# A change to a kernel

A Trainium2 kernel in raw Bass. Each change is traced through the code before it is run; then its result is given, and at the end why.

## The inputs

From the reference program:

~~~python
kernel_name = 'mk_flamingo_gated_d1_seqx_r8_9073a9'
~~~

The reference program's inputs, by name, type and shape:

~~~text
x: float32 [32, 64, 512]
ctx_4096: float32 [32, 64, 512]
g_xattn: float32 [1]
g_ffn: float32 [1]
L0_xattn_Wq: float32 [4096, 512]
L0_xattn_Wk: float32 [1024, 512]
L0_xattn_Wv: float32 [1024, 512]
L0_xattn_Wd: float32 [512, 4096]
L0_ffn_gate_w: float32 [1792, 512]
L0_ffn_gate_su: float32 [1792, 4]
L0_ffn_gate_sv: float32 [4, 512]
L0_ffn_up_w: float32 [1792, 512]
L0_ffn_up_su: float32 [1792, 4]
L0_ffn_up_sv: float32 [4, 512]
L0_ffn_down_w: float32 [512, 1792]
L0_ffn_down_su: float32 [512, 4]
L0_ffn_down_sv: float32 [4, 1792]
~~~

## The kernel

This version passes the check below. Parts that the changes do not touch are left out, as marked.

~~~python
from contextlib import ExitStack
import concourse.bass as bass
from concourse import mybir
F32 = mybir.dt.float32
F32R = mybir.dt.float32r
ALU = mybir.AluOpType
ACT = mybir.ActivationFunctionType
AX = mybir.AxisListType
P = 128
B, S, D = 32, 64, 512
T = B * S
TT = T // P
KC = D // P
HKV, G, DK = 8, 4, 128
C = 256
NCH = T // C
CB = C // S
CT = C // P
NU = HKV * NCH
I = 1792
NJ = I // P
NP = 3 * NJ
R = 4
SCALE = float(DK) ** -0.5
MASKED = -3.0e38
EPS = 1e-5
NB = 2
BT = T // (2 * NB)
NHP = HKV * G // 2
NQ = NB * NHP
NF = NB * NJ
def bass_flamingo_gated_block(nc, x, ctx_t, g_xattn, g_ffn, w1, wq, wd, wf, sf_l, sf_r, out):
    with ExitStack() as es:
        flamingo(nc, es, x, ctx_t, g_xattn, g_ffn, w1, wq, wd, wf, sf_l, sf_r, out)
def flamingo(nc, es, x, ctx_t, g_xattn, g_ffn, w1, wq, wd, wf, sf_l, sf_r, out):
    base = 16512
    def at(kib, name, shape, dt=F32):
        return nc.alloc_sbuf_tensor_at(name, shape, dt, offset=base + int(kib * 1024))
    def sem(name):
        return es.enter_context(nc.semaphore(name))
    def f32(ap):
        return ap.bitcast(F32)
    kd = nc.dram_tensor("k_scratch", [HKV, NCH, P, C], F32).ap()
    vd = nc.dram_tensor("v_scratch", [HKV, NCH, P, CT, DK], F32).ap()
    qd = nc.dram_tensor("q_scratch", [HKV, NCH, P, 2, CB, 2, S], F32).ap()
    ed = nc.dram_tensor("ffn_eff_scratch", [NP, P, D], F32).ap()
# ... lines 47 to 64 left out
    w1_raw = at(23, "w1_raw", [P, 2 * KC * 2, 512])
    wk_hi = at(79, "wk_hi", [P, HKV, KC, DK], F32R)
    wk_lo = at(95, "wk_lo", [P, HKV, KC, DK], F32R)
    c_hi = [at(111, "c_hi0", [P, KC, C], F32R), at(115, "c_hi1", [P, KC, C], F32R)]
    c_lo = [at(119, "c_lo0", [P, KC, C], F32R), at(123, "c_lo1", [P, KC, C], F32R)]
    k_st = at(127, "k_st", [P, HKV, C])
    wv_hi = at(163, "wv_hi", [P, 2, KC, 512], F32R)
    wv_lo = at(179, "wv_lo", [P, 2, KC, 512], F32R)
    v_st = at(195, "v_st", [P, 2, 4, CT, DK])
    c_raw = at(203, "c_raw", [P, KC, C])
    wq_raw = [at(135, "wq_raw0", [P, 2, D]), at(139, "wq_raw1", [P, 2, D])]
    ws = [at(143, "ws0", [P, 4, 2, DK]), at(201, "ws1", [P, 4, 2, DK])]
    wa_hi = [at(147, "wa_hi0", [P, 7, 2, DK], F32R), at(163, "wa_hi1", [P, 7, 2, DK], F32R)]
    wa_lo = [at(154, "wa_lo0", [P, 7, 2, DK], F32R), at(170, "wa_lo1", [P, 7, 2, DK], F32R)]
    q_st = [at(177, "q_st0", [P, 4, CB, 2, S]), at(185, "q_st1", [P, 4, CB, 2, S])]
    s1 = at(193, "s1", [P, BT])
    s5 = at(195, "s5", [P, BT])
    t1 = at(197, "t1", [P, BT])
    t2 = at(199, "t2", [P, BT])
    er_raw = [at(7, "er_raw0", [P, D]), at(205, "er_raw1", [P, D])]
    el_raw = [at(9, "el_raw0", [P, P]), at(207, "el_raw1", [P, P])]
# ... lines 86 to 90 left out
    X = at(23, "X", [P, TT, D])
# ... lines 92 to 118 left out
    bank = [es.enter_context(nc.psum_tensor(f"bank{i}", [P, 512], F32)) for i in range(8)]
# ... lines 120 to 122 left out
    d_ko = [sem(f"d_ko{n}") for n in range(4)]
# ... lines 124 to 141 left out
    a_xt, a_xhi, a_wa, a_s1, a_s5, a_c11 = (sem("a_xt"), sem("a_xhi"), sem("a_wa"), sem("a_s1"), sem("a_s5"),
                                            sem("a_c11"))
    a_lr, a_wd, a_exp, a_pt, a_o, a_xt2 = (sem("a_lr"), sem("a_wd"), sem("a_exp"), sem("a_pt"), sem("a_o"),
                                           sem("a_xt2"))
# ... lines 146 to 150 left out
    v_lr, v_e = sem("v_lr"), sem("v_e")
# ... lines 152 to 156 left out
    E_KV = NP - NQ
    E_FROM = NCH - E_KV // 2
    STATS = {3 * n: 4 + n for n in range(4)}
    APPLY = {3 * n + 1: 4 + n for n in range(4)}
    COLUMNS = {3 * n + 2: 4 + n for n in range(4)}
    X_HI = {3 * n + 3: 4 + n for n in range(4)}
    X_LO = {3 * n + 4: 4 + n for n in range(4)}
    WD_FIRST = range(24, 28)
    def wq_pair(q):
        n = q % NHP
        return n // 2, n % 2
    NWD = NU // 4
    def second(u):
        return u % (NU // 2) // 4, 4 * (u // (NU // 2)) + u % 4
    def last_unit(m):
        return NU // 2 * (m // 4) + NU // 2 - 4 + m % 4
    WD_STEP = {4 * k + 2 + n: (k + 1, (2 * n, 2 * n + 1)) for k in range(NWD - 1) for n in range(2)}
    ROWS1 = {36 + 6 * m: m for m in range(4)}
    COLUMNS1, SUMS1, HI1, LO1 = ({i + n: m for i, m in ROWS1.items()} for n in range(2, 6))
    ROWS2 = {0: 4, 2: 5, 4: 6, 7: 7}
    COLUMNS2 = {i + 2: m for i, m in ROWS2.items()}
    F_FIRST = NU - 3
    def d_buffer(n):
        return 0 if n % 2 == 0 else 1 if n < 9 else 2
    def ffn_tile(n, k):
        return 2 * (4 * (n // NJ) + k % 4) + k // 4
    block = es.enter_context(nc.Block())
    @block.sync
    def _(sp):
        def load_c(c):
            sp.wait_ge(a_chi, c)
            sp.wait_ge(c_split, c)
            sp.dma_start(c_raw[:, :, :], ctx_t[c]).then_inc(d_c, 16)
        def store_k(c):
            for n in range(4):
                sp.wait_ge(a_k, 4 * c + n + 1)
                sp.dma_start(kd[:, c].rearrange("h p t -> p h t")[:, 2 * n:2 * n + 2, :],
                             k_st[:, 2 * n:2 * n + 2, :]).then_inc(d_ko[n], 16)
        def store_v(c):
            for n in range(2):
                if n and c >= E_FROM:
                    load_lr(2 * (c - E_FROM) + 2)
                sp.wait_ge(v_v, 4 * c + 2 * n + 2)
                sp.dma_start(vd[:, c].rearrange("h p t d -> p h (t d)")[:, 4 * n:4 * n + 4, :],
                             v_st[:, n, :, :, :].rearrange("p h t d -> p h (t d)")).then_inc(d_vo[n], 16)
        def load_w1(part):
            i, j = W1_PARTS[part]
            sp.dma_start(w1_raw[:, i:j, :], w1[i:j].rearrange("n p d -> p n d")).then_inc(d_w1[part], 16)
        def load_x(m):
            if m:
                sp.wait_ge(p_xt, 2 * m)
            sp.dma_start(x_st[:, :, :], x[2 * m:2 * m + 2].rearrange("n p d -> p n d")).then_inc(d_x, 16)
        def load_wq(q):
            g, ep = wq_pair(q)
            if q >= 2:
                sp.wait_ge(g_wa, 3 * (q - 1))
            sp.dma_start(wq_raw[q % 2][:, :, :],
                         wq[g][:, ep * 2 * D:(ep + 1) * 2 * D].rearrange("p (e d) -> p e d", e=2)
                         ).then_inc(d_wq[q % 2], 16)
        def load_lr(m):
            if m:
                sp.wait_ge(v_lr, 3 * m)
            if m == E_KV:
                sp.wait_ge(a_chi, NCH)
                sp.wait_ge(c_split, NCH)
            sp.dma_start(el_raw[m >= E_KV][:, :], sf_l[m]).then_inc(d_lr, 16)
            sp.dma_start(er_raw[m >= E_KV][:, :], sf_r[m]).then_inc(d_lr, 16)
        def load_e(m):
            if m:
                sp.wait_ge(v_e, m)
            sp.dma_start(e_raw[:, :], wf[m]).then_inc(d_e, 16)
        def store_e(m):
            sp.wait_ge(v_e, m + 1)
            sp.dma_start(ed[m], e_eff[:, :]).then_inc(d_eo, 16)
        def store_q(q):
# ... lines 232 to 238 left out
        def load_wd(k):
            if k:
                sp.wait_ge(g_wd, 4 * k)
            sp.dma_start(wd_raw[:, :, :], wd[k % HKV].rearrange("p (e d) -> p e d", e=G)).then_inc(d_wd, 16)
# ... lines 243 to 252 left out
        def load_v(u):
            g, c = second(u)
            if u >= 2:
                sp.wait_ge(p_o, u - 1)
            sp.dma_start(v_sb[u % 2][:, :, :], vd[g, c]).then_inc(d_v[u % 2], 16)
# ... lines 258 to 301 left out
        for q in range(NQ):
# ... lines 303 to 312 left out
            if q == NHP + 5:
                sp.wait_ge(v_xlo, 8)
                for n in range(4):
                    sp.wait_ge(d_ko[n], 16 * NCH)
                for n in range(2):
                    sp.wait_ge(d_vo[n], 16 * NCH)
                for u in range(2):
                    load_q_k(u)
                    load_v(u)
        def load_f(n):
            j = n % NJ
            if n:
                sp.wait_ge(g_fw, 3 * n)
            sp.dma_start(f_raw[:, :, :], ed[3 * j:3 * j + 2].rearrange("n p d -> p n d")).then_inc(d_f, 16)
        def load_down(n):
            if n:
                sp.wait_ge(g_dn, n)
            sp.dma_start(dn_raw[:, :], ed[3 * (n % NJ) + 2]).then_inc(d_dn, 16)
        for i in range(NU):
# ... lines 332 to 337 left out
            if i == NU - 8:
                sp.wait_ge(d_eo, 16 * NP)
                for n in range(2):
                    sp.wait_ge(d_qo[n], 16 * NQ // 2)
                load_f(0)
                load_down(0)
# ... lines 344 to 357 left out
    def _(pe):
        def three_pass(to, pairs, start=True, stop=True, onto=False):
            n = 0
            for (ah, al), (bh, bl) in pairs:
                for a, b in ((ah, bh), (ah, bl), (al, bh)):
                    last = pe.matmul(to, a, b, start=(start and n == 0), stop=(stop and n == 3 * len(pairs) - 1),
                                     skip_group_check=onto)
                    n += 1
            return last
        def keys(c):
            p = c % 2
            if c:
                pe.wait_ge(a_chi, c + 1)
                pe.wait_ge(c_split, c + 1)
            for h in range(HKV):
                to = bank[(h // 2) % 2][:, (h % 2) * C:(h % 2 + 1) * C]
                if c == 0:
                    pe.wait_ge(v_wk, h + 1)
                if h % 2 == 0 and not (c == 0 and h < 4):
                    pe.wait_ge(a_k, 4 * c + h // 2 - 1)
                pairs = [((wk_hi[:, h, k, :], wk_lo[:, h, k, :]), (c_hi[p][:, k, :], c_lo[p][:, k, :]))
                         for k in range(KC)]
                if c == 0 and h == 0:
                    pe.wait_ge(v_c0, 1)
                    three_pass(to, pairs[:2], stop=False)
                    pe.wait_ge(c_split, 1)
                    last = three_pass(to, pairs[2:], start=False)
                else:
                    last = three_pass(to, pairs)
                if h % 2:
                    last.then_inc(p_k, 1)
        def values(c):
            p = c % 2
            for n in range(4):
# ... lines 392 to 396 left out
                three_pass(bank[2 + t][:, :],
                           [((c_hi[p][:, k, t * P:(t + 1) * P], c_lo[p][:, k, t * P:(t + 1) * P]),
                             (wv_hi[:, half, k, :], wv_lo[:, half, k, :])) for k in range(KC)]).then_inc(p_v, 1)
                if n == 2 and c >= E_FROM:
                    effective(2 * (c - E_FROM) + 1)
        def columns(m):
            for p in range(2):
                pe.wait_ge(v_xn, 2 * m + p + 1)
                if m:
                    pe.wait_ge(a_xt, 2 * m + p - 1)
                for k in range(KC):
                    last = pe.transpose(bank[4 + p][:, k * P:(k + 1) * P], x_st[:, p, k * P:(k + 1) * P], ident[:, :])
                last.then_inc(p_xt, 1)
        def effective(m):
            pe.wait_ge(v_lr, 3 * (m + 1))
            pe.wait_ge(a_lr, 2 * (m + 1))
            if m:
                pe.wait_ge(v_e, m)
            pe.matmul(bank[7][:, :], el[:, :], er[:, :], start=True, stop=True).then_inc(p_e, 1)
        pe.wait_ge(g_const, 6)
        keys(0)
        keys(1)
        values(0)
        values(1)
        for c in range(2, NCH):
            keys(c)
            if c >= E_FROM:
                effective(2 * (c - E_FROM))
            if 3 <= c <= 6:
                columns(c - 3)
            values(c)
        def product(q, n, to, a, b, onto=False):
            blk, p = q // NHP, q % 2
            three_pass(bank[to][:, :],
                       [((wa_hi[p][:, a, k, :], wa_lo[p][:, a, k, :]),
                         (xc_hi[blk][:, b, k, :], xc_lo[blk][:, b, k, :])) for k in range(2)],
                       start=not onto, onto=onto).then_inc(p_p[n], 1)
        def quad(q):
            pe.wait_ge(a_wa, 3 * (q + 1))
            pe.wait_ge(g_wa, 3 * (q + 1))
            pe.wait_ge(a_xhi, 4 * (q // NHP + 1))
            pe.wait_ge(v_xlo, 4 * (q // NHP + 1))
            if q:
                pe.wait_ge(a_c11, q)
            else:
                pe.wait_ge(a_k, 4 * NCH)
                pe.wait_ge(v_v, 4 * NCH)
            product(q, 1, 0, 0, 0)
            if q:
                pe.wait_ge(v_t2, q)
            product(q, 6, 1, 4, 4)
            if q:
                pe.wait_ge(v_c12, q)
            product(q, 5, 2, 3, 3)
            if q:
                pe.wait_ge(v_c21, q)
            product(q, 4, 3, 2, 6)
            pe.wait_ge(a_s1, q + 1)
            product(q, 2, 0, 1, 1, onto=True)
            pe.wait_ge(v_t1, q + 1)
            product(q, 7, 1, 5, 5, onto=True)
            effective(E_KV + q)
            pe.wait_ge(a_s5, q + 1)
            product(q, 3, 2, 6, 2, onto=True)
            if q in APPLY:
                columns(APPLY[q])
        def scores(u):
            pe.wait_ge(d_q[u % 2], 16 * (u // 2 + 1))
            pe.wait_ge(d_k[u % 2], 16 * (u // 2 + 1))
            if u:
                pe.wait_ge(v_add, u)
            for cb in range(CB):
                for ep in range(2):
                    n = 4 * (cb // 2) + 2 * ep + cb % 2
                    last = pe.matmul(bank[6][:, n * S:(n + 1) * S],
                                     q_sb[u % 2][:, ep, cb, :, :].rearrange("p e s -> p (e s)"),
                                     k_sb[u % 2][:, cb * S:(cb + 1) * S], start=True, stop=True)
            last.then_inc(p_s, 1)
        def prob_transposes(u):
            pe.wait_ge(v_p, u + 1)
            if u:
                pe.wait_ge(a_pt, u)
            else:
                pe.wait_ge(v_e, NP)
            for t in range(CT):
                for ep in range(2):
                    last = pe.transpose(bank[7][:, (2 * t + ep) * P:(2 * t + ep + 1) * P],
                                        prob[:, 4 * t + 2 * ep:4 * t + 2 * ep + 2, :].rearrange("p b k -> p (b k)"),
                                        ident[:, :])
            last.then_inc(p_pt, 1)
        def weighted_values(u):
            pe.wait_ge(a_pt, u + 1)
            pe.wait_ge(d_v[u % 2], 16 * (u // 2 + 1))
            if u:
                pe.wait_ge(v_o, 2 * u)
            else:
                pe.wait_ge(a_xt, 16)
            for t in range(CT):
                for b in range(2):
                    rows = slice(b * S, (b + 1) * S)
                    last = pe.matmul(bank[4 + b][:, t * 256:(t + 1) * 256], v_sb[u % 2][rows, t, :],
                                     pt[rows, t, :], start=True, stop=True)
            last.then_inc(p_o, 1)
        def output(u, t):
            par, ob = (u // 4) % 2, u % 2
            if t == 0:
                pe.wait_ge(a_o, 2 * u + 2)
                pe.wait_ge(v_o, 2 * u + 2)
                pe.wait_ge(g_wd, 4 * (u // 4) + 4)
                pe.wait_ge(a_wd, 4 * (u // 4) + 4)
            if u:
                pe.wait_ge(v_y, 2 * u + t - 1)
            else:
                pe.wait_ge(a_c11, NQ)
                pe.wait_ge(v_t2, NQ)
            three_pass(bank[t if u < NU - 1 else 4 + t][:, :],
                       [((o_hi[ob][:, e, t * P:(t + 1) * P], o_lo[ob][:, e, t * P:(t + 1) * P]),
                         (wd_hi[par][:, e, :], wd_lo[par][:, e, :])) for e in range(G)]).then_inc(p_y, 1)
        def columns2(m, banks):
            for p in range(2):
                pe.wait_ge(g_xn, 2 * m + p + 1)
                for k in range(KC):
                    last = pe.transpose(bank[banks[p]][:, k * P:(k + 1) * P], xn2[:, p, k * P:(k + 1) * P], ident[:, :])
                last.then_inc(p_xt2, 1)
        for q in range(NQ - 1):
            quad(q)
        scores(0)
        quad(NQ - 1)
        for i in range(1, NU + 1):
            if i >= 2:
                output(i - 2, 0)
            if i <= NU:
                prob_transposes(i - 1)
            if i < NU:
                scores(i)
            if i in COLUMNS1:
                if COLUMNS1[i] == 0:
                    pe.wait_ge(v_c12, NQ)
                    pe.wait_ge(v_c21, NQ)
                else:
                    pe.wait_ge(a_xt2, 2 * COLUMNS1[i])
                columns2(COLUMNS1[i], (2, 3))
            if i <= NU:
                weighted_values(i - 1)
            if i >= 2:
                output(i - 2, 1)
        def ffn_product(n, number, to, a, b, onto=False):
            blk = n // NJ
            lo = x2_lo_last[:, :, 0] if blk == 1 and b == 6 else x2_lo[blk][:, :, b]
            three_pass(bank[to][:, :].rearrange("p (s t) -> p s t", s=4),
                       [((wf_hi[:, a, k, :], wf_lo[:, a, k, :]), (x2_hi[blk][:, :, b, k, :], lo[:, :, k, :]))
                        for k in range(2)], start=not onto, onto=onto).then_inc(p_f[number], 1)
        def gate_up(n):
            if n % NJ == 0:
                pe.wait_ge(a_x2hi, 4 * (n // NJ + 1))
                pe.wait_ge(v_x2lo, 4 if n == 0 else 12)
            pe.wait_ge(a_fw, 3 * n + 1)
            pe.wait_ge(g_fw, 3 * n + 1)
            if n:
                pe.wait_ge(v_d, 2 * n - 1)
            else:
                pe.wait_ge(v_y, 2 * (NU - 1))
            ffn_product(n, 1, 0, 0, 0)
            pe.wait_ge(a_fw, 3 * n + 3)
# ... lines 561 to 581 left out
        def down(n):
# ... lines 583 to 586 left out
            if n + 1 in COLUMNS2:
                pe.wait_ge(a_xt2, 2 * COLUMNS2[n + 1] + 2)
            for k in range(8):
                half, cols = k // 4, slice(k % 4 * P, (k % 4 + 1) * P)
                if 8 * n + k >= 4:
                    pe.wait_ge(v_yf, 8 * n + k - 3)
                elif k < 2:
                    pe.wait_ge(v_y, 2 * NU)
                else:
                    pe.wait_ge(v_add if k == 2 else a_pt, NU)
                to = bank[4 + k % 4][:, :]
                pe.matmul(to, d_hi[b][:, half, cols], dn_hi[:, :], start=True, stop=False)
# ... lines 599 to 610 left out
    def _(a):
        def chi(c):
            a.wait_ge(d_c, 16 * (c + 1))
            if c >= 2:
                a.wait_ge(p_v, 4 * (c - 1))
            a.activation(c_hi[c % 2][:, :, :], c_raw[:, :, :], ACT.Copy).then_inc(a_chi, 1)
        def keys_out(c):
            for n in range(4):
                a.wait_ge(p_k, 4 * c + n + 1)
                if c:
                    a.wait_ge(d_ko[n], 16 * c)
                if n == 2 and c >= E_FROM:
                    lr_hi(2 * (c - E_FROM))
                a.activation(k_st[:, 2 * n:2 * n + 2, :], bank[n % 2][:, :].rearrange("p (h t) -> p h t", h=2),
                             ACT.Copy).then_inc(a_k, 1)
        def x_columns(m):
            a.wait_ge(p_xt, 2 * m + 1)
            if m:
                a.wait_ge(v_xlo, m)
            a.activation(xb[:, 1:3, :, :], bank[4][:, :].rearrange("p (n k t) -> p n k t", n=2, k=2),
                         ACT.Copy).then_inc(a_xt, 1)
            a.wait_ge(p_xt, 2 * m + 2)
            a.activation(xb[:, 0:4:3, :, :], bank[5][:, :].rearrange("p (n k t) -> p n k t", n=2, k=2),
                         ACT.Copy).then_inc(a_xt, 1)
        def x_hi(m):
            blk, s = m // 4, m % 4
# ... lines 637 to 639 left out
            if m == 4:
                a.wait_ge(p_k, 4 * NCH)
                a.wait_ge(p_v, 4 * NCH)
            a.activation(xc_hi[blk][:, :, :, s * P:(s + 1) * P].rearrange("p n k t -> p (n k) t"),
                         xb[:, 1:8, :, :].rearrange("p n k t -> p (n k) t"), ACT.Copy).then_inc(a_xhi, 1)
        def left_hi(q):
            p = q % 2
            a.wait_ge(d_wq[p], 16 * (q // 2 + 1))
            if q >= 2:
                a.wait_ge(p_p[3], q - 1)
            if q == 1:
                a.wait_ge(p_v, 4 * NCH)
            a.activation(wa_hi[p][:, 0:2, :, :].rearrange("p n k d -> p (n k d)"), wq_raw[p][:, 0, :],
                         ACT.Copy).then_inc(a_wa, 1)
            a.activation(wa_hi[p][:, 2, :, :].rearrange("p k d -> p (k d)"), wq_raw[p][:, 1, D // 2:],
                         ACT.Copy).then_inc(a_wa, 1)
            a.wait_ge(g_s, 4 * (q + 1))
            a.activation(wa_hi[p][:, 3:7, :, :], ws[p][:, :, :, :], ACT.Copy).then_inc(a_wa, 1)
        def lr_hi(m):
            a.wait_ge(d_lr, 32 * (m + 1))
            if m:
                a.wait_ge(p_e, m)
            a.activation(el[:, :], el_raw[m >= E_KV][:, :], ACT.Copy).then_inc(a_lr, 1)
            a.activation(er[:, :], er_raw[m >= E_KV][:, :], ACT.Copy).then_inc(a_lr, 1)
        def quad(q):
            if q + 1 < NQ:
                left_hi(q + 1)
            a.wait_ge(p_p[1], q + 1)
            if q:
                a.wait_ge(v_t2, q)
            a.activation(s1[:, :], bank[0][:, :], ACT.Copy).then_inc(a_s1, 1)
            lr_hi(E_KV + q)
            a.wait_ge(p_p[5], q + 1)
            if q:
                a.wait_ge(v_c22, q)
            else:
                for n in range(2):
                    a.wait_ge(d_vo[n], 16 * NCH)
            a.activation(s5[:, :], bank[2][:, :], ACT.Copy).then_inc(a_s5, 1)
            if q in COLUMNS:
                x_columns(COLUMNS[q])
            a.wait_ge(p_p[2], q + 1)
            if q >= 2:
                a.wait_ge(d_qo[q % 2], 16 * (q // 2))
            a.activation(q_st[q % 2][:, :, 0:2, 0, :], bank[0][:, :].rearrange("p (n c s) -> p n c s", n=4, c=2),
                         ACT.Copy).then_inc(a_c11, 1)
            if q in X_HI:
                x_hi(X_HI[q])
        def output_hi(k, e):
            if e == 0:
                a.wait_ge(d_wd, 16 * (k + 1))
                if k >= 2:
                    a.wait_ge(p_y, 8 * (k - 1))
                if k == 1:
                    a.wait_ge(p_p[3], NQ)
                    a.wait_ge(v_e, NP)
            a.activation(wd_hi[k % 2][:, e, :], wd_raw[:, e, :], ACT.Copy).then_inc(a_wd, 1)
        def exponentials(u):
            a.wait_ge(v_sub, u + 1)
            a.activation(prob[:, :, :], prob[:, :, :], ACT.Exp, scale=SCALE).then_inc(a_exp, 1)
        def probs_out(u):
            a.wait_ge(p_pt, u + 1)
            if u:
                a.wait_ge(p_o, u)
            a.activation(pt[:, :, :].rearrange("p t k -> p (t k)"), bank[7][:, :], ACT.Copy).then_inc(a_pt, 1)
        def out_hi(u):
            a.wait_ge(p_o, u + 1)
            if u >= 2:
                a.wait_ge(p_y, 2 * u - 2)
            for b in range(2):
                a.activation(o_hi[u % 2][:, :, :].rearrange("p e (t b s) -> p b t e s", t=CT, b=2)[:, b],
                             bank[4 + b][:, :].rearrange("p (t e s) -> p t e s", t=CT, e=G),
                             ACT.Copy).then_inc(a_o, 1)
        def x2_columns(m, banks):
            a.wait_ge(p_xt2, 2 * m + 1)
            if m:
                a.wait_ge(v_x2lo, m if m <= 4 else 2 * m - 4)
            a.activation(xb2[:, 1:3, :, :], bank[banks[0]][:, :].rearrange("p (n k t) -> p n k t", n=2, k=2),
                         ACT.Copy).then_inc(a_xt2, 1)
            a.wait_ge(p_xt2, 2 * m + 2)
            a.activation(xb2[:, 0:4:3, :, :], bank[banks[1]][:, :].rearrange("p (n k t) -> p n k t", n=2, k=2),
                         ACT.Copy).then_inc(a_xt2, 1)
        def x2_hi_of(m):
            blk, s = m // 4, m % 4
            if m < 4:
                a.wait_ge(g_t2, 4 * (m + 1))
            else:
                a.wait_ge(v_x2s, 4 * (m - 3))
            if m == 4:
                a.wait_ge(p_y, 2 * NU)
            if m == 7:
                a.wait_ge(p_yf, 8 * 8)
            a.activation(x2_hi[blk][:, s].rearrange("p n k t -> p (n k) t"),
                         xb2[:, 1:8, :, :].rearrange("p n k t -> p (n k) t"), ACT.Copy).then_inc(a_x2hi, 1)
        def gate_up_hi(n, part):
            if part == 0:
                a.wait_ge(d_f, 16 * (n + 1))
                if n:
                    a.wait_ge(p_f[2], n)
                a.activation(wf_hi[:, 0:2, :, :].rearrange("p n k d -> p (n k d)"), f_raw[:, 0, :],
                             ACT.Copy).then_inc(a_fw, 1)
            if part == 1:
                if n:
                    a.wait_ge(p_f[4], n)
                a.activation(wf_hi[:, 2, :, :].rearrange("p k d -> p (k d)"), f_raw[:, 1, D // 2:],
                             ACT.Copy).then_inc(a_fw, 1)
            if part == 2:
                if n:
                    a.wait_ge(p_f[3], n)
                a.wait_ge(g_fs, 4 * (n + 1))
                a.activation(wf_hi[:, 3:7, :, :], fs[:, :, :, :], ACT.Copy).then_inc(a_fw, 1)
        def down_hi(n):
            a.wait_ge(d_dn, 16 * (n + 1))
            if n:
                a.wait_ge(p_yf, 8 * n)
            a.activation(dn_hi[:, :], dn_raw[:, :], ACT.Copy).then_inc(a_dn, 1)
        def d_hi_of(n, half):
            a.wait_ge(v_m, 2 * n + half + 1)
            if n >= 2:
                a.wait_ge(p_yf, 8 * (n - 1))
            if n == 9:
                a.wait_ge(v_x2lo, 12)
            a.activation(d_hi[d_buffer(n)][:, half, :], bank[2 * half][:, :], ACT.Copy).then_inc(a_d, 1)
        def ffn(n):
            a.wait_ge(p_f[1], n + 1)
            if n:
                a.wait_ge(v_m, 2 * n - 1)
            a.activation(f1[:, :], bank[0][:, :], ACT.Copy).then_inc(a_f1, 1)
            if n in COLUMNS2:
                x2_columns(COLUMNS2[n], (4, 5))
            a.wait_ge(p_f[5], n + 1)
            if n:
                a.wait_ge(v_m, 2 * n)
            a.activation(f5[:, :], bank[2][:, :], ACT.Copy).then_inc(a_f5, 1)
            a.wait_ge(p_f[2], n + 1)
            a.activation(bank[0][:, :], bank[0][:, :], ACT.Silu).then_inc(a_silu, 1)
            if n + 1 < NF:
                gate_up_hi(n + 1, 0)
                gate_up_hi(n + 1, 1)
            if n in COLUMNS2:
                x2_hi_of(COLUMNS2[n])
            d_hi_of(n, 0)
            if n + 1 < NF:
                gate_up_hi(n + 1, 2)
            a.wait_ge(v_f12, n + 1)
            a.activation(bank[2][:, :], bank[2][:, :], ACT.Silu).then_inc(a_silu, 1)
            d_hi_of(n, 1)
            down_hi(n)
        a.wait_ge(d_c0, 16)
        a.activation(c_hi[0][:, :2, :], c_raw[:, :2, :], ACT.Copy).then_inc(a_c0, 1)
        for n in range(HKV):
            if n == 1:
                a.wait_ge(d_c, 16)
                a.activation(c_hi[0][:, 2:, :], c_raw[:, 2:, :], ACT.Copy).then_inc(a_chi, 1)
            a.wait_ge(d_w1[n // 2 + 1 if n else 0], 16)
            a.activation(wk_hi[:, n, :, :].rearrange("p k d -> p (k d)"), w1_raw[:, n, :], ACT.Copy).then_inc(a_w1, 1)
        chi(1)
        keys_out(0)
# ... lines 798 to 801 left out
        for c in range(2, NCH):
            if c + 1 < NCH:
                chi(c + 1)
            keys_out(c)
            if c >= E_FROM:
                lr_hi(2 * (c - E_FROM) + 1)
            if 3 <= c <= 6:
                x_columns(c - 3)
                x_hi(c - 3)
        left_hi(0)
        for q in range(NQ):
            quad(q)
            if q in WD_FIRST:
                if q == WD_FIRST[0]:
                    a.wait_ge(p_p[3], NHP)
                output_hi(0, q - WD_FIRST[0])
        exponentials(0)
        for i in range(1, NU + 1):
            if i <= NU:
                probs_out(i - 1)
                out_hi(i - 1)
            if i < NU:
                exponentials(i)
            if i in COLUMNS1:
                x2_columns(COLUMNS1[i], (2, 3))
            if i in HI1:
                x2_hi_of(HI1[i])
            if i in WD_STEP:
                k, heads = WD_STEP[i]
                for e in heads:
# ... lines 832 to 838 left out
    def _(v):
        def c0_lo(half):
            part = slice(2 * half, 2 * half + 2)
            v.wait_ge(a_chi if half else a_c0, 1)
            v.tensor_tensor(c_lo[0][:, part, :], c_raw[:, part, :], f32(c_hi[0][:, part, :]),
                            ALU.subtract).then_inc(c_split if half else v_c0, 1)
        def values_out(c):
            for n in range(4):
# ... lines 847 to 868 left out
        def stats1(m):
            v.wait_ge(d_x, 16 * (m + 1))
            if m:
                v.wait_ge(v_xn, 2 * m)
            ln_stats(m, lambda p: x_st[:, p, :])
        def apply1(m):
            v.wait_ge(g_pow, m + 1)
            for p in range(2):
                v.tensor_scalar(x_st[:, p, :], x_st[:, p, :], mean[:, p:p + 1], rstd[:, p:p + 1], ALU.subtract,
                                ALU.mult).then_inc(v_xn, 1)
        def x_lo(m):
            blk, s = m // 4, m % 4
            v.wait_ge(a_xhi, m + 1)
            if m == 4:
                v.wait_ge(p_v, 4 * NCH)
                for n in range(4):
                    v.wait_ge(d_ko[n], 16 * NCH)
            cols = slice(s * P, (s + 1) * P)
            v.tensor_tensor(xc_lo[blk][:, :, :, cols].rearrange("p n k t -> p (n k) t"),
                            xb[:, 1:8, :, :].rearrange("p n k t -> p (n k) t"),
                            f32(xc_hi[blk][:, :, :, cols]).rearrange("p n k t -> p (n k) t"),
                            ALU.subtract).then_inc(v_xlo, 1)
        def lr_lo(m):
            v.wait_ge(a_lr, 2 * (m + 1))
            n = m >= E_KV
            for to, raw, part in ((el, el_raw[n], slice(32, 64)), (el, el_raw[n], slice(96, 128)),
                                  (er, er_raw[n], slice(64, 128))):
                v.tensor_tensor(to[part, :], raw[part, :], f32(to[part, :]), ALU.subtract).then_inc(v_lr, 1)
        def effective(m):
            v.wait_ge(p_e, m + 1)
            v.wait_ge(d_e, 16 * (m + 1))
            if m:
                v.wait_ge(d_eo, 16 * m)
            v.tensor_tensor(e_eff[:, :], bank[7][:, :], e_raw[:, :], ALU.mult).then_inc(v_e, 1)
        def quad(q):
            def split(ap):
                return ap.rearrange("p (n c s) -> p n c s", n=4, c=2)
            if q == 0:
                for n in range(2):
                    v.wait_ge(d_vo[n], 16 * NCH)
            else:
                v.wait_ge(v_c12, q)
            v.wait_ge(p_p[6], q + 1)
            v.wait_ge(a_s1, q + 1)
            v.tensor_tensor(t1[:, :], bank[1][:, :], s1[:, :], ALU.add).then_inc(v_t1, 1)
            lr_lo(E_KV + q)
            if q in STATS:
                stats1(STATS[q])
            if q in APPLY:
                apply1(APPLY[q])
            if q in X_LO:
                x_lo(X_LO[q])
            v.wait_ge(p_p[7], q + 1)
            if q:
                v.wait_ge(v_c21, q)
            v.tensor_tensor(t2[:, :], bank[1][:, :], s1[:, :], ALU.add).then_inc(v_t2, 1)
            v.wait_ge(v_t2, q + 1)
            v.wait_ge(a_s5, q + 1)
            if q >= 2:
                v.wait_ge(d_qo[q % 2], 16 * (q // 2))
            to = q_st[q % 2]
            v.tensor_tensor(to[:, :, 2:4, 1, :], split(t2[:, :]), split(s5[:, :]), ALU.add).then_inc(v_c22, 1)
            v.wait_ge(p_p[4], q + 1)
            v.tensor_tensor(to[:, :, 0:2, 1, :], split(t2[:, :]), split(bank[3][:, :]),
                            ALU.subtract).then_inc(v_c21, 1)
            v.wait_ge(p_p[3], q + 1)
            v.tensor_tensor(to[:, :, 2:4, 0, :], split(bank[2][:, :]), split(t1[:, :]), ALU.add).then_inc(v_c12, 1)
            effective(E_KV + q)
        rows = [P, CB * G // 2, S]
        def masked_minus_max(u):
            v.wait_ge(p_s, u + 1)
            if u:
                v.wait_ge(p_pt, u)
            v.tensor_tensor(prob[:, :, :], bank[6][:, :].rearrange("p (n k) -> p n k", k=S),
                            mask[:, :].rearrange("p (o k) -> p o k", o=1).broadcast_to(rows), ALU.add
                            ).then_inc(v_add, 1)
            v.wait_ge(v_add, u + 1)
            v.tensor_reduce(row_max[:, :], prob[:, :, :], AX.X, ALU.max).then_inc(v_max, 1)
            v.wait_ge(v_max, u + 1)
            v.tensor_tensor(prob[:, :, :], prob[:, :, :],
                            row_max[:, :].rearrange("p (n o) -> p n o", o=1).broadcast_to(rows),
                            ALU.subtract).then_inc(v_sub, 1)
        def normalised(u):
            v.wait_ge(a_exp, u + 1)
            v.tensor_reduce(row_sum[:, :], prob[:, :, :], AX.X, ALU.add).then_inc(v_sum, 1)
            v.wait_ge(v_sum, u + 1)
            v.reciprocal(row_inv[:, :], row_sum[:, :]).then_inc(v_inv, 1)
            v.wait_ge(v_inv, u + 1)
            v.tensor_tensor(prob[:, :, :], prob[:, :, :],
                            row_inv[:, :].rearrange("p (n o) -> p n o", o=1).broadcast_to(rows),
                            ALU.mult).then_inc(v_p, 1)
        def out_lo(u):
            if u >= 2:
                v.wait_ge(p_y, 2 * u - 2)
            if u == 1:
                v.wait_ge(d_eo, 16 * NP)
            for b in range(2):
                v.wait_ge(a_o, 2 * u + b + 1)
                lo, hi = (o[:, :, :].rearrange("p e (t b s) -> p b t e s", t=CT, b=2)[:, b]
                          for o in (o_lo[u % 2], o_hi[u % 2]))
                v.tensor_tensor(lo, bank[4 + b][:, :].rearrange("p (t e s) -> p t e s", t=CT, e=G), f32(hi),
                                ALU.subtract).then_inc(v_o, 1)
        def add_to_x(u, t):
            v.wait_ge(p_y, 2 * u + t + 1)
            if u == 0 and t == 0:
                v.wait_ge(d_X, 64)
            to = X[:, CT * second(u)[1] + t, :]
            v.scalar_tensor_tensor(to, bank[t if u < NU - 1 else 4 + t][:, :], tg[:, 0:1], to, ALU.mult, ALU.add).then_inc(v_y, 1)
        def stats2(m):
            v.wait_ge(v_y, 2 * last_unit(m) + 2)
            if m:
                v.wait_ge(g_xn, 2 * m)
            ln_stats(8 + m, lambda p: X[:, 2 * m + p, :])
        def x2_sums(m):
# ... lines 983 to 989 left out
            v.tensor_tensor(xb2[:, 7], xb2[:, 5], xb2[:, 2], ALU.subtract).then_inc(v_x2s, 1)
        def x2_lo_of(m):
            blk, s = m // 4, m % 4
            v.wait_ge(a_x2hi, m + 1)
            for to, part in [(x2_lo[0], slice(0, 7))] if blk == 0 else [(x2_lo[1], slice(0, 6)),
                                                                        (x2_lo_last, slice(6, 7))]:
                v.tensor_tensor(to[:, s].rearrange("p n k t -> p (n k) t"),
                                xb2[:, 1 + part.start:1 + part.stop, :, :].rearrange("p n k t -> p (n k) t"),
                                f32(x2_hi[blk][:, s, part]).rearrange("p n k t -> p (n k) t"),
                                ALU.subtract).then_inc(v_x2lo, 1)
        def ffn_sums(n):
            v.wait_ge(p_f[6], n + 1)
            v.wait_ge(a_f1, n + 1)
            if n:
                v.wait_ge(v_f12, n)
            v.tensor_tensor(ft1[:, :], bank[1][:, :], f1[:, :], ALU.add).then_inc(v_f1, 1)
        def gated(n):
# ... lines 1007 to 1016 left out
            v.tensor_tensor(bank[2][:, :], bank[2][:, :], ft1[:, :], ALU.add).then_inc(v_f12, 1)
        def d_lo_of(n, half):
            v.wait_ge(a_d, 2 * n + half + 1)
            if n >= 2:
                v.wait_ge(p_yf, 8 * (n - 1))
            v.tensor_tensor(d_lo[d_buffer(n)][:, half, :], bank[2 * half][:, :], f32(d_hi[d_buffer(n)][:, half, :]),
                            ALU.subtract).then_inc(v_d, 1)
        def gated_second(n):
            v.wait_ge(a_silu, 2 * n + 2)
            v.wait_ge(g_c22, n + 1)
            v.tensor_tensor(bank[2][:, :], bank[2][:, :], f5[:, :], ALU.mult).then_inc(v_m, 1)
        def add_ffn(n, tiles):
            for k in tiles:
                v.wait_ge(p_yf, 8 * n + k + 1)
                to = X[:, ffn_tile(n, k), :]
                v.scalar_tensor_tensor(to, bank[4 + k % 4][:, :], tg[:, 1:2], to, ALU.mult, ALU.add).then_inc(v_yf, 1)
# ... lines 1033 to 1042 left out
        for n in range(2 * KC):
# ... lines 1044 to 1047 left out
            v.tensor_tensor(wv_lo[:, half, k, :], w1_raw[:, HKV + n, :], f32(wv_hi[:, half, k, :]),
                            ALU.subtract).then_inc(v_wv, 1)
        for c in range(NCH):
            if c >= E_FROM:
                lr_lo(2 * (c - E_FROM))
                effective(2 * (c - E_FROM))
            values_out(c)
            if c >= E_FROM:
                effective(2 * (c - E_FROM) + 1)
            if 3 <= c <= 6:
                x_lo(c - 3)
            if 2 <= c <= 5:
                stats1(c - 2)
                apply1(c - 2)
        for q in range(NQ):
            quad(q)
            if q == NQ - 2:
                masked_minus_max(0)
        v.wait_ge(a_tanh, 1)
        normalised(0)
        for i in range(1, NU + 1):
            if i in ROWS1:
                stats2(ROWS1[i])
            if i >= 2:
                add_to_x(i - 2, 0)
            if i < NU:
                masked_minus_max(i)
            if i <= NU:
                out_lo(i - 1)
            if i < NU:
                normalised(i)
            if i in LO1:
                x2_lo_of(LO1[i])
            if i >= 2:
                add_to_x(i - 2, 1)
        for n in range(NF):
            ffn_sums(n)
            if n in COLUMNS2:
                x2_sums(COLUMNS2[n])
            gated(n)
            if n == 0:
                for t in range(2):
                    add_to_x(NU - 1, t)
            if n >= 2:
                add_ffn(n - 1, range(4))
            if n in COLUMNS2:
                x2_lo_of(COLUMNS2[n])
            d_lo_of(n, 0)
            gated_second(n)
            if n >= 2:
                add_ffn(n - 1, (4, 5))
            d_lo_of(n, 1)
            if n >= 1:
                add_ffn(n - 1, (6, 7) if n >= 2 else range(8))
            if n in ROWS2:
                stats2(ROWS2[n])
        add_ffn(NF - 1, range(8))
    @block.gpsimd
    def _(g):
        g.memset(ident[:, :], 0.0).then_inc(g_const, 1)
        g.memset(mask2[:, :, :], 0.0).then_inc(g_const, 1)
        g.memset(neg_half[:, :], -0.5).then_inc(g_const, 1)
        g.wait_ge(g_const, 3)
# ... lines 1111 to 1114 left out
        def c_lo_of(c):
            g.wait_ge(a_chi, c + 1)
            if c >= 2:
                g.wait_ge(p_v, 4 * (c - 1))
            g.tensor_tensor(c_lo[c % 2][:, :, :], c_raw[:, :, :], f32(c_hi[c % 2][:, :, :]),
                            ALU.subtract).then_inc(c_split, 1)
        def ln_pow(n):
            g.wait_ge(v_eps, n + 1)
            g.tensor_tensor(rstd[:, :], veps[:, :], neg_half[:, :], ALU.pow).then_inc(g_pow, 1)
# ... lines 1124 to 1128 left out
            g.tensor_tensor(xb[:, 5], xb[:, 3], xb[:, 4], ALU.subtract).then_inc(g_t, 1)
            g.wait_ge(g_t, 4 * m + 3)
            g.tensor_tensor(xb[:, 7], xb[:, 5], xb[:, 2], ALU.subtract).then_inc(g_t, 1)
        def left_sums(q):
            p = q % 2
            g.wait_ge(d_wq[p], 16 * (q // 2 + 1))
            if q >= 2:
                g.wait_ge(a_wa, 3 * (q - 1))
            if q == 1:
                g.wait_ge(a_chi, NCH)
                for n in range(2):
                    g.wait_ge(d_vo[n], 16 * NCH)
            a11, a12 = wq_raw[p][:, 0, :D // 2], wq_raw[p][:, 0, D // 2:]
            a21, a22 = wq_raw[p][:, 1, :D // 2], wq_raw[p][:, 1, D // 2:]
            to = [ws[p][:, n, :, :].rearrange("p k d -> p (k d)") for n in range(4)]
            g.tensor_tensor(to[0], a21, a22, ALU.add).then_inc(g_s, 1)
            g.tensor_tensor(to[2], a11, a21, ALU.subtract).then_inc(g_s, 1)
            g.wait_ge(g_s, 4 * q + 1)
            g.tensor_tensor(to[1], to[0], a11, ALU.subtract).then_inc(g_s, 1)
            g.wait_ge(g_s, 4 * q + 3)
            g.tensor_tensor(to[3], a12, to[1], ALU.subtract).then_inc(g_s, 1)
        def left_lo(q):
            p = q % 2
            raws = (wq_raw[p][:, 0, :], wq_raw[p][:, 1, D // 2:], ws[p][:, :, :, :].rearrange("p n k d -> p (n k d)"))
            for n, (part, raw) in enumerate(zip((slice(0, 2), slice(2, 3), slice(3, 7)), raws)):
                g.wait_ge(a_wa, 3 * q + n + 1)
                g.tensor_tensor(wa_lo[p][:, part, :, :].rearrange("p n k d -> p (n k d)"), raw,
                                f32(wa_hi[p][:, part, :, :]).rearrange("p n k d -> p (n k d)"),
                                ALU.subtract).then_inc(g_wa, 1)
        def output_lo(h, e):
            g.wait_ge(a_wd, 4 * h + e + 1)
            g.tensor_tensor(wd_lo[h % 2][:, e, :], wd_raw[:, e, :], f32(wd_hi[h % 2][:, e, :]),
                            ALU.subtract).then_inc(g_wd, 1)
        def apply2(m):
            g.wait_ge(g_pow, 8 + m + 1)
            if m:
                g.wait_ge(p_xt2, 2 * m)
            for p in range(2):
                g.tensor_scalar(xn2[:, p, :], X[:, 2 * m + p, :], mean[:, p:p + 1], rstd[:, p:p + 1], ALU.subtract,
                                ALU.mult).then_inc(g_xn, 1)
# ... lines 1169 to 1197 left out
        def down_lo(n):
            g.wait_ge(a_dn, n + 1)
            g.tensor_tensor(dn_lo[:, :], dn_raw[:, :], f32(dn_hi[:, :]), ALU.subtract).then_inc(g_dn, 1)
        def second_up(n):
            g.wait_ge(v_f2, n + 1)
            g.wait_ge(a_f5, n + 1)
            g.tensor_tensor(f5[:, :], ft2[:, :], f5[:, :], ALU.add).then_inc(g_c22, 1)
# ... lines 1205 to 1258 left out
def kernel(**inputs):
# ... lines 1260 to 1289 left out
    args = [nc.dram_tensor(f"in_{k}", v.shape, F32, kind="ExternalInput").ap() for k, v in arrays.items()]
    out = nc.dram_tensor("out", [TT, P, D], F32, kind="ExternalOutput").ap()
# ... lines 1292 to 1295 left out
~~~

## The check

Each version is built for the chip and then run in the instruction-level simulator with its race detector on. The run must end, and the outputs must be finite and agree with the reference within bounds. A version can fail by a data race, a semaphore race, a deadlock, NaN or inf, wrong values, a read of memory that it has not written, or a refusal by the build. The simulator fills memory that was never written with NaN and refuses most reads of bytes that still belong to an earlier tile. The race detector takes semaphore waits and drains, with what follows from them, as order. Queue order serves between TensorE's matmuls and transposes, except in the row-tile case below; on another engine it does not order a compute instruction's write after an earlier compute instruction's read, whatever the distance. It also counts as data races, when nothing orders them, two engines on one PSUM bank and 32-partition quadrant, reads included; two matmuls from different row tiles of one tiling mode into one bank and quadrant; and two Pool instructions in which different Q7 cores both read or both write the same 16 partitions, the cores being counted from each operand's start partition. A wait on an engine's compute instruction covers its earlier compute instructions. Most reads of SBUF or PSUM bytes last written under another tensor's name are refused, padding included.

## Change 1, to the kernel above

~~~diff
--- before.py
+++ after.py
@@ -73,7 +73,7 @@
     v_st = at(195, "v_st", [P, 2, 4, CT, DK])
     c_raw = at(203, "c_raw", [P, KC, C])
     wq_raw = [at(135, "wq_raw0", [P, 2, D]), at(139, "wq_raw1", [P, 2, D])]
-    ws = [at(143, "ws0", [P, 4, 2, DK]), at(201, "ws1", [P, 4, 2, DK])]
+    ws = [at(143, "ws0", [P, 4, 2, DK]), at(201, "ws1", [P, 4, 2, DK]), at(127, "ws2", [P, 4, 2, DK])]
     wa_hi = [at(147, "wa_hi0", [P, 7, 2, DK], F32R), at(163, "wa_hi1", [P, 7, 2, DK], F32R)]
     wa_lo = [at(154, "wa_lo0", [P, 7, 2, DK], F32R), at(170, "wa_lo1", [P, 7, 2, DK], F32R)]
     q_st = [at(177, "q_st0", [P, 4, CB, 2, S]), at(185, "q_st1", [P, 4, CB, 2, S])]
@@ -173,7 +173,7 @@
     WD_STEP = {4 * k + 2 + n: (k + 1, (2 * n, 2 * n + 1)) for k in range(NWD - 1) for n in range(2)}
     ROWS1 = {36 + 6 * m: m for m in range(4)}
     COLUMNS1, SUMS1, HI1, LO1 = ({i + n: m for i, m in ROWS1.items()} for n in range(2, 6))
-    ROWS2 = {0: 4, 2: 5, 4: 6, 7: 7}
+    ROWS2 = {0: 4, 2: 5, 4: 6, 6: 7}
     COLUMNS2 = {i + 2: m for i, m in ROWS2.items()}
     F_FIRST = NU - 3
     def d_buffer(n):
@@ -412,6 +412,8 @@
             pe.wait_ge(a_lr, 2 * (m + 1))
             if m:
                 pe.wait_ge(v_e, m)
+            if m == NP - 1:
+                pe.wait_ge(a_pt, 1)
             pe.matmul(bank[7][:, :], el[:, :], er[:, :], start=True, stop=True).then_inc(p_e, 1)
         pe.wait_ge(g_const, 6)
         keys(0)
@@ -474,10 +476,12 @@
             last.then_inc(p_s, 1)
         def prob_transposes(u):
             pe.wait_ge(v_p, u + 1)
+            if u == 1:
+                pe.wait_ge(v_e, NP)
             if u:
                 pe.wait_ge(a_pt, u)
             else:
-                pe.wait_ge(v_e, NP)
+                pe.wait_ge(v_e, NP - 1)
             for t in range(CT):
                 for ep in range(2):
                     last = pe.transpose(bank[7][:, (2 * t + ep) * P:(2 * t + ep + 1) * P],
@@ -518,15 +522,17 @@
                 for k in range(KC):
                     last = pe.transpose(bank[banks[p]][:, k * P:(k + 1) * P], xn2[:, p, k * P:(k + 1) * P], ident[:, :])
                 last.then_inc(p_xt2, 1)
-        for q in range(NQ - 1):
+        for q in range(NQ):
+            if q == NQ - 2:
+                scores(0)
+            if q == NQ - 1:
+                prob_transposes(0)
+                scores(1)
+                weighted_values(0)
             quad(q)
-        scores(0)
-        quad(NQ - 1)
-        for i in range(1, NU + 1):
-            if i >= 2:
-                output(i - 2, 0)
-            if i <= NU:
-                prob_transposes(i - 1)
+        for i in range(2, NU + 1):
+            output(i - 2, 0)
+            prob_transposes(i - 1)
             if i < NU:
                 scores(i)
             if i in COLUMNS1:
@@ -536,10 +542,10 @@
                 else:
                     pe.wait_ge(a_xt2, 2 * COLUMNS1[i])
                 columns2(COLUMNS1[i], (2, 3))
-            if i <= NU:
+            if i < NU:
                 weighted_values(i - 1)
-            if i >= 2:
-                output(i - 2, 1)
+            output(i - 2, 1)
+        weighted_values(NU - 1)
         def ffn_product(n, number, to, a, b, onto=False):
             blk = n // NJ
             lo = x2_lo_last[:, :, 0] if blk == 1 and b == 6 else x2_lo[blk][:, :, b]
@@ -619,7 +625,7 @@
                 a.wait_ge(p_k, 4 * c + n + 1)
                 if c:
                     a.wait_ge(d_ko[n], 16 * c)
-                if n == 2 and c >= E_FROM:
+                if n == 1 and c >= E_FROM:
                     lr_hi(2 * (c - E_FROM))
                 a.activation(k_st[:, 2 * n:2 * n + 2, :], bank[n % 2][:, :].rearrange("p (h t) -> p h t", h=2),
                              ACT.Copy).then_inc(a_k, 1)
@@ -654,7 +660,7 @@
             a.activation(wa_hi[p][:, 2, :, :].rearrange("p k d -> p (k d)"), wq_raw[p][:, 1, D // 2:],
                          ACT.Copy).then_inc(a_wa, 1)
             a.wait_ge(g_s, 4 * (q + 1))
-            a.activation(wa_hi[p][:, 3:7, :, :], ws[p][:, :, :, :], ACT.Copy).then_inc(a_wa, 1)
+            a.activation(wa_hi[p][:, 3:7, :, :], ws[2 if q == 1 else p][:, :, :, :], ACT.Copy).then_inc(a_wa, 1)
         def lr_hi(m):
             a.wait_ge(d_lr, 32 * (m + 1))
             if m:
@@ -662,7 +668,10 @@
             a.activation(el[:, :], el_raw[m >= E_KV][:, :], ACT.Copy).then_inc(a_lr, 1)
             a.activation(er[:, :], er_raw[m >= E_KV][:, :], ACT.Copy).then_inc(a_lr, 1)
         def quad(q):
-            if q + 1 < NQ:
+            if q == NQ - 1:
+                probs_out(0)
+                out_hi(0)
+            elif q:
                 left_hi(q + 1)
             a.wait_ge(p_p[1], q + 1)
             if q:
@@ -676,6 +685,10 @@
                 for n in range(2):
                     a.wait_ge(d_vo[n], 16 * NCH)
             a.activation(s5[:, :], bank[2][:, :], ACT.Copy).then_inc(a_s5, 1)
+            if q == 0:
+                left_hi(1)
+            if q >= NQ - 2:
+                exponentials(q - NQ + 2)
             if q in COLUMNS:
                 x_columns(COLUMNS[q])
             a.wait_ge(p_p[2], q + 1)
@@ -776,14 +789,14 @@
             if n + 1 < NF:
                 gate_up_hi(n + 1, 0)
                 gate_up_hi(n + 1, 1)
-            if n in COLUMNS2:
-                x2_hi_of(COLUMNS2[n])
             d_hi_of(n, 0)
             if n + 1 < NF:
                 gate_up_hi(n + 1, 2)
             a.wait_ge(v_f12, n + 1)
             a.activation(bank[2][:, :], bank[2][:, :], ACT.Silu).then_inc(a_silu, 1)
             d_hi_of(n, 1)
+            if n in COLUMNS2:
+                x2_hi_of(COLUMNS2[n])
             down_hi(n)
         a.wait_ge(d_c0, 16)
         a.activation(c_hi[0][:, :2, :], c_raw[:, :2, :], ACT.Copy).then_inc(a_c0, 1)
@@ -815,11 +828,9 @@
                 if q == WD_FIRST[0]:
                     a.wait_ge(p_p[3], NHP)
                 output_hi(0, q - WD_FIRST[0])
-        exponentials(0)
-        for i in range(1, NU + 1):
-            if i <= NU:
-                probs_out(i - 1)
-                out_hi(i - 1)
+        for i in range(2, NU + 1):
+            probs_out(i - 1)
+            out_hi(i - 1)
             if i < NU:
                 exponentials(i)
             if i in COLUMNS1:
@@ -916,12 +927,14 @@
                 stats1(STATS[q])
             if q in APPLY:
                 apply1(APPLY[q])
-            if q in X_LO:
-                x_lo(X_LO[q])
+            if q >= NQ - 2:
+                normalised(q - NQ + 2)
             v.wait_ge(p_p[7], q + 1)
             if q:
                 v.wait_ge(v_c21, q)
             v.tensor_tensor(t2[:, :], bank[1][:, :], s1[:, :], ALU.add).then_inc(v_t2, 1)
+            if q >= NQ - 2:
+                effective(E_KV + q)
             v.wait_ge(v_t2, q + 1)
             v.wait_ge(a_s5, q + 1)
             if q >= 2:
@@ -933,7 +946,10 @@
                             ALU.subtract).then_inc(v_c21, 1)
             v.wait_ge(p_p[3], q + 1)
             v.tensor_tensor(to[:, :, 2:4, 0, :], split(bank[2][:, :]), split(t1[:, :]), ALU.add).then_inc(v_c12, 1)
-            effective(E_KV + q)
+            if q < NQ - 2:
+                effective(E_KV + q)
+            if q in X_LO:
+                x_lo(X_LO[q])
         rows = [P, CB * G // 2, S]
         def masked_minus_max(u):
             v.wait_ge(p_s, u + 1)
@@ -1060,26 +1076,25 @@
                 stats1(c - 2)
                 apply1(c - 2)
         for q in range(NQ):
-            quad(q)
             if q == NQ - 2:
                 masked_minus_max(0)
+            if q == NQ - 1:
+                masked_minus_max(1)
+                out_lo(0)
+            quad(q)
         v.wait_ge(a_tanh, 1)
-        normalised(0)
-        for i in range(1, NU + 1):
+        for i in range(2, NU + 1):
+            add_to_x(i - 2, 0)
+            if i < NU:
+                masked_minus_max(i)
+            out_lo(i - 1)
+            if i < NU:
+                normalised(i)
+            add_to_x(i - 2, 1)
+            if i in LO1:
+                x2_lo_of(LO1[i])
             if i in ROWS1:
                 stats2(ROWS1[i])
-            if i >= 2:
-                add_to_x(i - 2, 0)
-            if i < NU:
-                masked_minus_max(i)
-            if i <= NU:
-                out_lo(i - 1)
-            if i < NU:
-                normalised(i)
-            if i in LO1:
-                x2_lo_of(LO1[i])
-            if i >= 2:
-                add_to_x(i - 2, 1)
         for n in range(NF):
             ffn_sums(n)
             if n in COLUMNS2:
@@ -1088,17 +1103,19 @@
             if n == 0:
                 for t in range(2):
                     add_to_x(NU - 1, t)
-            if n >= 2:
-                add_ffn(n - 1, range(4))
+            if n:
+                add_ffn(n - 1, (0, 1))
+            d_lo_of(n, 0)
+            if n:
+                add_ffn(n - 1, (2, 3))
+            gated_second(n)
+            if n:
+                add_ffn(n - 1, (4,))
+            d_lo_of(n, 1)
+            if n:
+                add_ffn(n - 1, (5, 6, 7))
             if n in COLUMNS2:
                 x2_lo_of(COLUMNS2[n])
-            d_lo_of(n, 0)
-            gated_second(n)
-            if n >= 2:
-                add_ffn(n - 1, (4, 5))
-            d_lo_of(n, 1)
-            if n >= 1:
-                add_ffn(n - 1, (6, 7) if n >= 2 else range(8))
             if n in ROWS2:
                 stats2(ROWS2[n])
         add_ffn(NF - 1, range(8))
@@ -1135,12 +1152,15 @@
             if q >= 2:
                 g.wait_ge(a_wa, 3 * (q - 1))
             if q == 1:
+                for n in range(4):
+                    g.wait_ge(d_ko[n], 16 * NCH)
+            if q == 3:
                 g.wait_ge(a_chi, NCH)
                 for n in range(2):
                     g.wait_ge(d_vo[n], 16 * NCH)
             a11, a12 = wq_raw[p][:, 0, :D // 2], wq_raw[p][:, 0, D // 2:]
             a21, a22 = wq_raw[p][:, 1, :D // 2], wq_raw[p][:, 1, D // 2:]
-            to = [ws[p][:, n, :, :].rearrange("p k d -> p (k d)") for n in range(4)]
+            to = [ws[2 if q == 1 else p][:, n, :, :].rearrange("p k d -> p (k d)") for n in range(4)]
             g.tensor_tensor(to[0], a21, a22, ALU.add).then_inc(g_s, 1)
             g.tensor_tensor(to[2], a11, a21, ALU.subtract).then_inc(g_s, 1)
             g.wait_ge(g_s, 4 * q + 1)
@@ -1149,7 +1169,7 @@
             g.tensor_tensor(to[3], a12, to[1], ALU.subtract).then_inc(g_s, 1)
         def left_lo(q):
             p = q % 2
-            raws = (wq_raw[p][:, 0, :], wq_raw[p][:, 1, D // 2:], ws[p][:, :, :, :].rearrange("p n k d -> p (n k d)"))
+            raws = (wq_raw[p][:, 0, :], wq_raw[p][:, 1, D // 2:], ws[2 if q == 1 else p][:, :, :, :].rearrange("p n k d -> p (n k d)"))
             for n, (part, raw) in enumerate(zip((slice(0, 2), slice(2, 3), slice(3, 7)), raws)):
                 g.wait_ge(a_wa, 3 * q + n + 1)
                 g.tensor_tensor(wa_lo[p][:, part, :, :].rearrange("p n k d -> p (n k d)"), raw,
~~~

### Trace

1. The diff, in order.
- `ws` gains `ws2` at 127 KiB, 4 KiB, over the first half of `k_st` (127 to 135).
- `ROWS2` moves row 7 from n=7 to n=6, so `COLUMNS2` has 8:7 in place of 9:7.
- PE `effective(41)` waits `a_pt` 1. `prob_transposes(0)` waits `v_e` 41; `prob_transposes(1)` waits `v_e` 42.
- PE runs `scores(0)` before quad 30, and the transposes of 0, `scores(1)` and `weighted_values(0)` before quad 31. The unit loop starts at 2; the last `weighted_values` follows `output(62, 1)`.
- ACT: `lr_hi` one key pair earlier; `left_hi(1)` after s5 of quad 0; `probs_out(0)`, `out_hi(0)` and the exponentials inside quads 30 and 31; `x2_hi_of` after `d_hi_of(n, 1)`.
- DVE: `normalised` and an earlier `effective` in quads 30 and 31; `x_lo` at quad end; masks and `out_lo(0)` before the quads; `stats2`, `x2_lo_of` and `add_ffn` reordered.
- Pool: `left_sums(1)` waits `d_ko`; the `a_chi` and `d_vo` waits move to q=3.

2. Constants: NCH=8, NU=64, NJ=14, NP=42, NQ=32, NF=28, E_KV=10, E_FROM=3. `NP - 1` is 41, the `v_e` count after `effective(40)`, quad 30.

3. Is `ws2` written while `k_st` is being stored? `left_sums(1)` waits all four `d_ko[n]` at `16 * NCH`, so every store has finished reading. Pool writes all four quarters; ACT reads them after `g_s` 8, and `left_lo(1)` after `a_wa` 6. `x_lo(4)` also waits `d_ko`, so `xc_lo[1]` probably lies here too. It runs on DVE in quad 4. PE quad 1 waits `g_wa` 6, and DVE needs that quad's products, so both `ws2` reads precede it. Closed.

4. `ws1` is at 201 to 205, over `v_st` and `c_raw`. Its first writer is now `left_sums(3)`, which waits `a_chi` 8 and `d_vo`. Pool's own `c_raw` read is covered by `c_split`, then the PE products, then the last v store. `left_sums(5)` waits `a_wa` 12 and, through `load_wq(5)`, `g_wa` 12. Closed.

5. Does `left_hi` still cover every q? q=0 calls `left_hi(1)` after s5, q=1..30 call 2..31, and q=31 none. PE quad 1 waits `a_wa` 6; s5 of quad 0 needs only product 5 of quad 0. No cycle.

6. `lr_hi` at n=1: keys c, h=6, waits `a_k` 4c+2, now behind `d_lr` and `p_e` 2(c-3). The last needed effective product is in `values(c-1)`. The load cannot lie behind the later part of `store_k(c)`, since the old code already held `a_k` 4c+3 for it. For c=4, `store_v(3)` issues `load_lr(2)`. Closed.

7. `x_lo` at quad end: `x_lo(4)` in quad 4 raises `v_xlo` to 5, which `x_columns(5)` in quad 5 awaits. The last is quad 13, `v_xlo` 8, before PE quad 16. DVE's end of quad 4 does not need ACT's quad 5. Closed.

8. Quad 30. PE issues `scores(0)` into bank 6; DVE masks and raises `v_sub` 1 before its quad. ACT reaches `exponentials(0)` after s5, raising `a_exp` 1. DVE, after `lr_lo(40)`, normalises. PE product 7 needs only `v_t1` 31, already raised. `effective(40)` then reads bank 7 and `v_e` becomes 41. No cycle.

9. Quad 31. PE transposes into bank 7 after `v_p` 1 and `v_e` 41. ACT `probs_out(0)` raises `a_pt` 1; PE `weighted_values(0)` uses banks 4 and 5 after `a_xt` 16, reached in quad 11. DVE `masked_minus_max(1)` waits `p_s` 2 and `p_pt` 1 before rewriting `prob`; `out_lo(0)` waits `a_o` 1 and 2. PE `effective(41)` rewrites bank 7 after `a_pt` 1 and `v_lr` 126, raised before `normalised(1)`. `normalised(1)` needs `a_exp` 2, behind s5, which needs product 5 only. No cycle.

10. Does `prob_transposes(1)` meet `effective(41)` in bank 7? It waits `v_e` 42 and `a_pt` 1. Closed. `output(0, 0)` waits `a_c11` 32 and `v_t2` 32 for banks 0 and 1.

11. The early units write `prob`, `pt`, `o_hi[0]` and `o_lo[0]` while quad 31 still reads its operands. Their addresses are in lines 86 to 118, left out, so an overlap cannot be formed. This stays the main uncertainty. `o_lo[1]` keeps its `d_eo` wait and `wd_hi[1]` its `p_p[3]` and `v_e` waits.

12. Where the SP queue loads `e_raw` relative to `store_q` lies in `quad_dmas`, left out. `effective(41)` now precedes c22 of quad 31; printed `load_e(41)` asks only `v_e` 41.

13. Unit loop, i=2: `output(0, 0)`, transposes 1, `scores(2)` with `v_add` 2, `weighted_values(1)` with `v_o` 2. All counts come from earlier trips. A middle trip, i=36: `stats2(0)` needs `v_y` 58, long past. Moving it to the trip's end still precedes columns at 38. i=64: `output(62, 1)` needs `v_y` 124 and then `weighted_values(63)` needs `v_o` 126; ACT and DVE follow without a cycle.

14. FFN, n=1: `add_ffn(0, (0, 1))` now precedes `d_lo_of(1, 0)`. `down(0)` needs d of n=0. Banks recycle: k=4 waits the add of k=0, k=7 that of k=3, all in DVE order. The last trip adds 26 inside, then `add_ffn(27)`.

15. Row 7: `stats2(7)` at n=6 reads X tiles 14 and 15; for n<14 `ffn_tile` is 0 to 7, so no conflict. It waits `g_xn` 14, from row 6 started at n=4. `x2_hi_of(7)` at n=8 waits `p_yf` 64, so `down(0)` to `down(7)`. Buffer 1 serves n=1,3,5,7, so its readers are finished. `down(7)` waits `a_xt2` 16, raised earlier in ACT's n=8. `x2_lo_of(7)` makes `v_x2lo` 12, before ACT's n=9 wait. Closed.

16. `columns2` in the FFN reuses banks 4 and 5, and the add of k=5 moved behind `d_lo_of(n, 1)`. The wait before that call is in left-out lines of `gate_up`; no fault can be shown.

17. Printed lines give no cycle and no unordered access. The riskiest new access is the transposes and `effective(41)` sharing bank 7, closed by `pe.wait_ge(a_pt, 1)` and `pe.wait_ge(v_e, NP)`. The remainder is a data race through hidden addresses or the hidden bank 5 wait. The forecast is a pass.

Verdict before the run: it passes the check (chance of passing: 70 in 100).

### Result

The version passed the check. It also gave the right result on a Trainium2 chip.

## Why change 1 passed

A near version deadlocked:

~~~text
DeadlockException: Deadlock detected!
simulate(): machine quiescent with 20 timeline(s) still parked — deadlock:
  Core 0: DVE waits for ACT, ACT waits for DVE.
  Core 0: DVE is stuck at I-15986 (EventSemaphore, just before kernel.py:1038): a_d (Sem198) is 18 and must be >= 19. ACT I-12462 (Activation, kernel.py:775) would add 1, but ACT is stuck at it; 37 more instructions would add to it.
  Core 0: ACT is stuck at I-12462 (Acti
~~~

From that version to this one:

~~~diff
--- before.py
+++ after.py
@@ -174,5 +174,5 @@
     ROWS1 = {36 + 6 * m: m for m in range(4)}
     COLUMNS1, SUMS1, HI1, LO1 = ({i + n: m for i, m in ROWS1.items()} for n in range(2, 6))
-    ROWS2 = {0: 4, 2: 5, 4: 6, 7: 7}
+    ROWS2 = {0: 4, 2: 5, 4: 6, 6: 7}
     COLUMNS2 = {i + 2: m for i, m in ROWS2.items()}
     F_FIRST = NU - 3
~~~

The riskiest place is `d_hi_of(9, 0)` on ACT, which holds `if n == 9: a.wait_ge(v_x2lo, 12)`. `x2_lo_of` raises `v_x2lo` once for each of rows 0 to 3 and twice for each of rows 4 to 7, so 12 needs row 7. The change moves `x2_lo_of` on DVE behind both `d_lo_of` calls, and `x2_hi_of` on ACT behind both `d_hi_of` calls.

`6: 7` in `ROWS2` puts row 7 in `COLUMNS2` at trip 8, so 12 is reached before ACT asks for it in trip 9.

The near version differs only in `7: 7`, which puts row 7 in trip 9. DVE then stops in `d_lo_of(9, 0)` at `a_d` 2·9 + 0 + 1 = 19, with 18 raised by trips 0 to 8. The increment belongs to ACT's I-12462. The message is cut before naming ACT's semaphore, but the code gives `v_x2lo` 12, whose last increments stand behind DVE's stop. The total of 56 `a_d` increments leaves 18 + 1 + 37.

Before the change `7: 7` was safe: both row-7 calls preceded the `d` calls of their trip. The rule comes from code and message: a wait cannot be met by work queued behind an instruction that needs the waiter's work at or behind that wait.

The trace in hindsight. Step 15 decided it: "`x2_lo_of(7)` makes `v_x2lo` 12, before ACT's n=9 wait". It did not say that the old `7: 7` would now deadlock.

Step 5, "needs only product 5 of quad 0", is false: that s5 also waits `d_vo` at `16 * NCH`, 128. Step 9, "needs product 5 only", is false: s5 of quad 31 also waits `v_c22` 31, raised in quad 30. Neither makes a cycle. Step 13, "All counts come from earlier trips", is false for `a_pt` 2, which `weighted_values(1)` also awaits: ACT's `probs_out(1)` raises it in the same trip, after transposes that PE has issued before that wait, so it makes no cycle either.

Steps 11, 12 and 16 rested on left-out lines, and step 3 guessed the place of `xc_lo[1]`. The pass with the race detector on settles those doubts for the simulator; the chip run gave the right result.

To carry over. When a change moves a producer later within a loop trip on one engine, check each hard-coded trip wait on its count, here `n == 9` for `v_x2lo` 12, and make sure the producer comes before any instruction of its engine that needs the waiter's work at or behind that wait.
